# A change to a kernel

A Trainium2 kernel in raw Bass. Each change is traced through the code before it is run; then its result is given, and at the end why.

## The inputs

From the reference program:

~~~python
kernel_name = 'mk_decoder_preln_d2_seqx_r8_2d64e8'
~~~

The reference program's inputs, by name, type and shape:

~~~text
x: float32 [32, 64, 128]
ctx_512: float32 [32, 64, 64]
itok_BxS2xS_0_7: int32 [32, 64, 64]
L0_attn_wq: float32 [128, 128]
L0_attn_bq: float32 [128]
L0_attn_wk: float32 [128, 128]
L0_attn_bk: float32 [128]
L0_attn_wv: float32 [128, 128]
L0_attn_bv: float32 [128]
L0_attn_wo: float32 [128, 128]
L0_attn_bo: float32 [128]
L0_xattn_Wq: float32 [128, 1024]
L0_xattn_Wk: float32 [64, 1024]
L0_xattn_Wv: float32 [64, 1024]
L0_xattn_Wo: float32 [1024, 128]
L0_xattn_bo: float32 [128]
L0_ffn_W1: float32 [128, 32]
L0_ffn_b1: float32 [32]
L0_ffn_W2: float32 [32, 8]
L0_ffn_b2: float32 [8]
L0_ffn_Wa: float32 [8, 128, 512]
L0_ffn_Wb: float32 [8, 512, 128]
L1_attn_Wq: float32 [128, 128]
L1_attn_Wk: float32 [128, 128]
L1_attn_Wv: float32 [128, 128]
L1_attn_Wo: float32 [128, 128]
L1_attn_norm_w: float32 [16]
L1_xattn_proj_in: float32 [8, 256, 128]
L1_xattn_proj_out: float32 [8, 128, 256]
L1_ffn_Wr: float32 [128, 16]
L1_ffn_br: float32 [16]
L1_ffn_W1: float32 [16, 128, 512]
L1_ffn_W3: float32 [16, 128, 512]
L1_ffn_W2: float32 [16, 512, 128]
L1_ffn_gamma: float32 [16, 128]
L1_ffn_beta: float32 [16, 128]
~~~

## The kernel

This version passes the check below. Parts that the changes do not touch are left out, as marked.

~~~python
from contextlib import ExitStack
import numpy as np
import concourse.bass as bass
from concourse import mybir
from concourse.alu_op_type import AluOpType as ALU
ACT = mybir.ActivationFunctionType
AX = mybir.AxisListType
F32 = mybir.dt.float32
I32 = mybir.dt.int32
U32 = mybir.dt.uint32
F32R = mybir.dt.float32r
B, S, D = 32, 64, 128
P = 128
T = B * S // P
EPS = 1e-5
H0, DH0 = 16, 8
HX, DX = 16, 64
CD = 64
JX = HX * CD // P
E0, F0, K0, R0 = 8, 512, 3, 32
H1, D1 = 8, 16
EX, FX = 8, 256
E1, F1, K1 = 16, 512, 2
SLOTS = (K1 * B * S + E1 * (P - 1)) // P
CAP = T * P
SPARE_ROW = E1 * CAP
IDLE = K1 * B * S
CONST_WIDTHS = [P, P + H0, H1, P, P, E1, SLOTS, E1, K1 * T, 1]
G = 4
# ... lines 30 to 35 stand in the diff
ZHALVES = 2 * ZSLOTS
C0, CX, C1 = F0 // P, FX // P, F1 // P
ZONE_LAG, ENS_LAG = 5, 9
ZONE_PART, ENS_PART = E0 * F0 // T, EX * FX // T
class Tally:
    def __init__(self, sem, unit=1):
        self.sem, self.unit, self.n = sem, unit, 0
    def on(self, instruction):
        instruction.then_inc(self.sem, self.unit)
        self.n += self.unit
        return self.n
class NormSemaphores:
    def __init__(self, sem, name):
        self.moments, self.root, self.normed = sem(f"{name}_moments"), sem(f"{name}_root"), sem(f"{name}_normed")
        self.turned, self.moved = sem(f"{name}_turned"), sem(f"{name}_moved")
class Norm:
    def __init__(self, sems, base, buffers, turn, h_of, hT_of, rounds=False):
        self.h, self.stat, self.mv, self.ve, self.rstd = buffers
        self.turn, self.h_of, self.hT_of, self.rounds = turn, h_of, hT_of, rounds
        self.moments, self.root = sems.moments, sems.root
        self.normed, self.turned, self.moved, self.base = sems.normed, sems.turned, sems.moved, base
def build(nc, a, out):
    a = dict(a)
    a["routed_rows"] = nc.dram_tensor("routed_rows", (SPARE_ROW + P, D + 1), F32, kind="Internal").ap()
    a["answers"] = nc.dram_tensor("answers", (IDLE + SLOTS * P, D), F32, kind="Internal").ap()
    ctx = ExitStack()
    with ctx:
        def sem(name):
            return ctx.enter_context(nc.semaphore(name))
        def sb(name, shape, dt=F32, at=None):
            return (at or ctx).enter_context(nc.sbuf_tensor(name, shape, dt))
        def twice(name, shape, dt=F32, at=None):
            return [sb(f"{name}{u}", shape, dt, at) for u in range(2)]
        def row(src, parts=P):
            return src.rearrange("(o n) -> o n", o=1).to_broadcast([parts, src.shape[0]])
        PE, DVE, ACTE, POOL, SP = nc.tensor, nc.vector, nc.scalar, nc.gpsimd, nc.sync
        banks = ctx.enter_context(nc.psum_tensor("banks", [P, 8, 512], F32))
        bank = [banks[:, k, :] for k in range(8)]
        X = sb("X", [P, T, D])
# ... lines 75 to 78 left out
        ident, same_head0, head_of1, causal, before, ids, slot_start, first_rows, places_of, idle_place = (
            consts[:, c:c + w] for c, w in zip(cut, CONST_WIDTHS))
# ... lines 81 to 91 left out
        wpi, wpo = sb("wpi", [P, EX, FX]), sb("wpo", [P, EX, CX, D])
# ... lines 93 to 96 left out
        picked, gate = sb("picked", [P, G, S]), sb("gate", [P, T, EX])
# ... lines 98 to 128 left out
        zslot_w = sb("zslot_w", [P, ZSLOTS], at=w3)
        zx = twice("zx", [P, 2, P], at=w3)
        zhid, zhidT = twice("zhid", [P, F0], at=w3), twice("zhidT", [P, C0, P], at=w3)
        zy, YT = twice("zy", [P, D], at=w3), sb("YT", [P, B * S], at=w3)
        w3.close()
        wz.close()
        w13 = sb("w13", [P, 2, E1 * F1])
        wpi_high, wpi_low = sb("wpi_high", [P, EX, FX]), sb("wpi_low", [P, EX, FX])
        rows = twice("rows", [P, G, K1, D + 1])
        lg, both = sb("lg", [P, G, E1]), sb("both", [P, G, E1])
        hots = [sb(f"hot{k}", [P, G, E1]) for k in range(K1)]
        earlier = sb("earlier", [P, G + 1, E1])
        rk = sb("rk", [P, K1, G])
        best8, best8_at, best8_f = sb("best8", [P, T, 8]), sb("best8_at", [P, G, 8], U32), sb("best8_f", [P, K1, G])
        row_at = sb("row_at", [P, K1, G], U32)
        place = sb("place", [P, G, E1])
        shares = sb("shares", [P, K1, T])
        next_row = sb("next_row", [P, E1])
        ones = sb("ones", [P, P])
        stat4, mv4, ve4, rstd4 = sb("stat4", [P, G, 6]), sb("mv4", [P, G, 2]), sb("ve4", [P, G]), sb("rstd4", [P, G])
        taken8, taken_step = sb("taken8", [1, E1 + 1]), sb("taken_step", [1, E1])
        hT4 = chosen[:].rearrange("p t s -> p (t s)")[:, 0:G * P].bitcast(F32).rearrange("p (t n) -> p t n", t=G)
        size, end, gap, size_i = sb("size", [1, E1]), sb("end", [1, E1]), sb("gap", [1, E1]), sb("size_i", [1, E1], I32)
        slot_ef = sb("slot_ef", [1, SLOTS])
        slot_e, slot_g, slot_row = (sb(n, [1, SLOTS], U32) for n in ("slot_e", "slot_g", "slot_row"))
        w4 = ExitStack()
        kT, qT = twice("kT", [P, P], at=w4), twice("qT", [P, P], at=w4)
        v1 = [sb(f"v1_{u}", [P, H1, 2 * D1], at=w4) for u in range(3)]
        in_hid = [t[:].rearrange("p c n -> p (c n)") for t in ghid]
        q4 = [t[:, 8 * P:12 * P].rearrange("p (s i) -> p s i", s=4) for t in in_hid]
        sm = [t[:, 12 * P:16 * P].rearrange("p (h i) -> p h i", h=H1) for t in in_hid]
        in_weight = weight[:].rearrange("p t k -> p (t k)")
        in_chosen = chosen[:].rearrange("p t k -> p (t k)").bitcast(F32)
# ... lines 162 to 167 stand in the diff
        eps_col = o_tok[0][:, S + 16:S + 17]
        w4.close()
        w6 = ExitStack()
        xg, yn = twice("xg", [P, D + 1], at=w6), [sb(f"yn{u}", [P, D], at=w6) for u in range(ANSWERS)]
        places, answer_at = sb("places", [P, SLOTS], at=w6), [sb(f"answer_at{u}", [P, 1], U32, at=w6) for u in range(ANSWERS)]
        aside, gb = twice("aside", [P, 1], at=w6), twice("gb", [P, 2 * D], at=w6)
        w6.close()
        silu = [t[:, 0, :] for t in ghid]
        prodT = [t[:, 1, :].rearrange("p (c n) -> p c n", n=P) for t in ghid]
        got = w13[:].rearrange("p k f -> p (k f)")[:, 0:T * K1 * D].rearrange("p (t k d) -> p t k d", k=K1, d=D)
        pe_end, dve_end, act_end, pool_end = sem("pe_end"), sem("dve_end"), sem("act_end"), sem("pool_end")
        first_ld, cx_ld, r_ld = Tally(sem("first_loaded"), 16), Tally(sem("cross_weights_loaded"), 16), Tally(sem("router_loaded"), 16)
        a_ld, t_ld = Tally(sem("causal_weights_loaded"), 16), Tally(sem("router1_loaded"), 16)
        zones_ld, ens_ld = Tally(sem("zone_weights_loaded"), 16), Tally(sem("ensemble_weights_loaded"), 16)
        experts_ld, narrow_ld = Tally(sem("expert_weights_loaded"), 16), Tally(sem("expert_second_weights_loaded"), 16)
        g_ld = Tally(sem("gates_loaded"), 16)
        out_st, padded = Tally(sem("stored"), 16), Tally(sem("rows_padded"), 16)
        filled = Tally(sem("filled"))
        folded, fold_moved_v, fold_moved_a = sem("folded"), sem("fold_moved_by_vector"), sem("fold_moved_by_scalar")
        stream_norms, store_norms = NormSemaphores(sem, "stream_norm"), NormSemaphores(sem, "store_norm")
        n0 = Norm(stream_norms, 0, norm_sets[0], bank[0][:, 0:P], lambda n: norm_sets[0][0][n % 2][:], lambda n: hT[n % 2][:])
        n0_added = sem("n0_added")
        q_made, kv_made, parts_made, biased = (sem(n) for n in ("q_made", "kv_made", "map_parts_made", "kv_biased"))
        mapped, sums_made, sums_masked, applied, divided0 = (sem(n) for n in ("mapped", "sums_made", "sums_masked", "applied", "divided0"))
        o_turned0, o_moved0, projected0, streamed0 = (sem(n) for n in ("o_turned0", "o_moved0", "projected0", "streamed0"))
        nx = Norm(stream_norms, T, norm_sets[0], bank[6][:, 0:P], lambda n: norm_sets[0][0][n % 2][:], lambda n: hT[n % 2][:])
        nz = Norm(store_norms, 0, norm_sets[1], bank[6][:, P:2 * P], lambda n: norm_sets[1][0][n % 2][:], lambda n: HT[:, n, :], rounds=True)
        nx_added, nz_added, nz_lowered, nz_pooled = sem("nx_added"), sem("nz_added"), sem("nz_lowered"), sem("nz_pooled")
        keys_in, vals_in = [sem(f"keys_in{u}") for u in range(2)], [sem(f"vals_in{u}") for u in range(2)]
        queried, q_moved, scored, shifted, raised = (sem(n) for n in ("queried", "q_moved", "scored", "shifted", "raised"))
        summed, shared, p_turned, p_moved = (sem(n) for n in ("summed", "shared", "p_turned", "p_moved"))
        mixed, mix_moved, projectedx, streamedx = (sem(n) for n in ("mixed", "mix_moved", "projectedx", "streamedx"))
        wza_rounded, wza_lowered = sem("wza_rounded"), sem("wza_lowered")
        z_step, z_raised, z_hid, z_logits = Tally(sem("zone_step")), sem("zone_raised"), sem("zone_hid"), sem("zone_logits")
        z_tanh, pad_made, z_ranked, z_listed = sem("zone_tanh"), sem("pad_made"), sem("zone_ranked"), sem("zone_slots_listed")
        z_picked, z_widened, z_gated, z_turned, z_moved = (sem(n) for n in ("z_picked", "z_widened", "z_gated", "z_turned", "z_moved"))
        z_narrowed, z_weighed, z_y_turned, z_added = (sem(n) for n in ("z_narrowed", "z_weighed", "z_y_turned", "z_added"))
        z_back, z_streamed = sem("z_back"), sem("z_streamed")
        gate_step = sem("gate_step")
        n1 = Norm(stream_norms, 2 * T, norm_sets[0], bank[3][:, 3 * P:4 * P], lambda n: norm_sets[0][0][n % 2][:], lambda n: hT[n % 2][:])
        ne = Norm(store_norms, T, norm_sets[1], bank[7][:, 0:P], lambda n: norm_sets[1][0][n % 2][:], lambda n: HT[:, n, :], rounds=True)
        ne_lowered = sem("ne_lowered")
        wo1_scaled = sem("wo1_scaled")
        causal_made, qkv_made, qkv_moved, spread, scored1, masked = (sem(n) for n in (
            "causal_made", "qkv_made", "qkv_moved", "spread", "scored1", "masked"))
        mixed1, taken1, squared1, summed1, rooted1, root_spread = (sem(n) for n in (
# ... lines 214 to 220 stand in the diff
        rows_in, affine_in = [sem(f"rows_in{u}") for u in range(2)], [sem(f"affine_in{u}") for u in range(2)]
        answered = [sem(f"answered{u}") for u in range(ANSWERS)]
        x_turned, x_moved, noted, addressed = (sem(n) for n in ("x_turned", "x_moved", "noted", "addressed"))
        gate_up, value_up, gated, product = (sem(n) for n in ("gate_up", "value_up", "gated", "product"))
        h_turned, h_moved, narrowed1 = sem("h_turned"), sem("h_moved"), sem("narrowed1")
        y_moments, y_root, y_centred, y_done = (sem(n) for n in ("y_moments", "y_root", "y_centred", "y_done"))
        arrived = [Tally(sem(f"answers_loaded{i}"), 16) for i in range(PIECES)]
        added = sem("added")
        def run(step, n, count=T):
            if 0 <= n < count:
                step(n)
        def ends(engine, k):
            engine.wait_ge(pe_end, k)
            engine.wait_ge(dve_end, k)
            engine.wait_ge(act_end, k)
            engine.wait_ge(pool_end, k)
        def norm_moments(z, n):
            if n > 1:
                DVE.wait_ge(z.normed, z.base + n - 1)
                DVE.wait_ge(z.moments, 3 * (z.base + n - 1))
            DVE.bn_stats(z.stat[n % 2][:], X[:, n, :]).then_inc(z.moments, 1)
        def norm_gather(z, n):
            DVE.wait_ge(z.moments, 3 * (z.base + n) + 1)
            if n > 1:
                DVE.wait_ge(z.normed, z.base + n - 1)
            DVE.bn_aggr(z.mv[n % 2][:], z.stat[n % 2][:]).then_inc(z.moments, 1)
        def norm_invert(z, n):
            DVE.wait_ge(z.moments, 3 * (z.base + n) + 2)
            if n > 1:
                DVE.wait_ge(z.root, z.base + n - 1)
            DVE.tensor_scalar(z.ve[n % 2][:], z.mv[n % 2][:, 1:2], EPS, None, ALU.add).then_inc(z.moments, 1)
        def norm_root(z, n):
            POOL.wait_ge(z.moments, 3 * (z.base + n + 1))
# ... lines 254 to 256 left out
        def norm_apply(z, n):
# ... lines 258 to 261 left out
            DVE.tensor_scalar(z.h_of(n), X[:, n, :], z.mv[n % 2][:, 0:1], z.rstd[n % 2][:, 0:1],
# ... lines 263 to 268 left out
        def norm_move(z, n):
            ACTE.wait_ge(z.turned, z.base + n + 1)
            dst = z.hT_of(n)
            ACTE.activation(dst.bitcast(F32R) if z.rounds else dst, z.turn, ACT.Copy).then_inc(z.moved, 1)
        zeroed = 4
        def sync_first():
            first_ld.on(SP.dma_start(X[:], a["x"].rearrange("b s d -> (b s) d").rearrange("(t p) d -> p t d", p=P)))
# ... lines 276 to 407 left out
        def lin_stream(n):
            DVE.wait_ge(projected0, n + 1)
            DVE.wait_ge(n0_added, n + 1)
            DVE.tensor_tensor(X[:, n, :], X[:, n, :], bank[6][:, 0:P], ALU.add).then_inc(streamed0, 1)
# ... lines 412 to 435 left out
        def lin_turn_move(n):
# ... lines 437 to 439 left out
            ACTE.activation(oT[n % 2][:], bank[5][:, 0:P], ACT.Copy).then_inc(o_moved0, 1)
# ... lines 441 to 459 left out
        def lin_add(n):
            POOL.wait_ge(n0.normed, n0.base + n + 1)
            POOL.tensor_tensor(X[:, n, :], X[:, n, :], bo0[:], ALU.add).then_inc(n0_added, 1)
# ... lines 463 to 483 left out
        def scalar_fold():
            ends(ACTE, 1)
            ACTE.wait_ge(folded, JX)
            for k in range(2):
                ACTE.activation(wvo[:, 4 * k:4 * k + 4, :], bank[2 + k][:].rearrange("p (j n) -> p j n", j=4), ACT.Copy).then_inc(fold_moved_a, 1)
# ... lines 489 to 556 left out
        def cross_shift(n):
            u = n % 2
            for k in range(2):
# ... lines 560 to 564 left out
                DVE.tensor_reduce(top[u][:, heads], s, AX.X, ALU.max).then_inc(shifted, 1)
# ... lines 566 to 568 left out
        def cross_share(n):
            u = n % 2
            for k in range(2):
# ... lines 572 to 575 left out
                DVE.tensor_reduce(tot[u][:, heads], pr[u][:, heads, :], AX.X, ALU.add).then_inc(summed, 1)
                DVE.wait_ge(summed, 4 * n + 2 * k + 1)
                DVE.reciprocal(tot[u][:, heads], tot[u][:, heads]).then_inc(summed, 1)
        def cross_stream(n):
            DVE.wait_ge(projectedx, n + 1)
            DVE.wait_ge(nx_added, n + 1)
            DVE.tensor_tensor(X[:, n, :], X[:, n, :], bank[7][:, 0:D], ALU.add).then_inc(streamedx, 1)
# ... lines 583 to 593 left out
        def zone_lower(n):
            DVE.wait_ge(nz.moved, nz.base + n + 1)
            DVE.tensor_tensor(HT_low[:, n, :].bitcast(F32R), nz.turn, HT[:, n, :], ALU.subtract).then_inc(nz_lowered, 1)
            DVE.tensor_reduce(pooled[:, 2 * n:2 * n + 2], nz.turn.rearrange("p (b n) -> p b n", b=2), AX.X, ALU.add).then_inc(nz_pooled, 1)
# ... lines 598 to 622 left out
        def cross_raise(n):
            for k in range(2):
                heads = slice(8 * k, 8 * k + 8)
                ACTE.wait_ge(shifted, 4 * n + 2 * k + 2)
                ACTE.activation(pr[n % 2][:, heads, :], pr[n % 2][:, heads, :], ACT.Exp, scale=DX ** -0.5).then_inc(raised, 1)
        def cross_turn_move(n):
            for k in range(2):
# ... lines 630 to 632 left out
                ACTE.activation(prT[n % 2][:, 4 * k:4 * k + 4, :], bank[4 + k][:].rearrange("p (j n) -> p j n", j=4),
                                ACT.Copy).then_inc(p_moved, 1)
        def cross_mix_move(n):
            for b in range(2):
# ... lines 637 to 639 left out
                ACTE.activation(ov[n % 2][:, :, b * S:(b + 1) * S], bank[4 + b][:].rearrange("p (j n) -> p j n", j=JX),
                                ACT.Copy).then_inc(mix_moved, 1)
        def cross_query_move(n):
            for k in range(2):
# ... lines 644 to 646 left out
                ACTE.activation(qx[n % 2][:, 4 * k:4 * k + 4, :], bank[k][:].rearrange("p (j n) -> p j n", j=4),
                                ACT.Copy).then_inc(q_moved, 1)
# ... lines 649 to 658 left out
        def cross_add(n):
            POOL.wait_ge(nx.normed, nx.base + n + 1)
            POOL.tensor_tensor(X[:, n, :], X[:, n, :], box[:], ALU.add).then_inc(nx_added, 1)
        def zone_add(n):
            POOL.wait_ge(nz.normed, nz.base + n + 1)
            POOL.tensor_tensor(X[:, n, :], X[:, n, :], norm_sets[1][0][n % 2][:], ALU.add).then_inc(nz_added, 1)
# ... lines 665 to 761 left out
        def tensor_zones():
# ... lines 763 to 774 left out
            for g in range(GROUPS):
# ... lines 776 to 786 left out
        def zone_move(n):
# ... lines 788 to 790 left out
            ACTE.activation(zhidT[n % 2][:], bank[2 + n % 2][:].rearrange("p (c n) -> p c n", c=C0), ACT.Copy).then_inc(z_moved, 1)
        def zone_weigh(n):
# ... lines 793 to 795 left out
            ACTE.activation(zy[n % 2][:], bank[4 + n % 2][:, 0:D], ACT.Copy, scale=zslot_w[:, n:n + 1]).then_inc(z_weighed, 1)
        def scalar_zones():
# ... lines 798 to 800 left out
            ACTE.activation(rh[:], bank[6][0:R0, 0:B], ACT.Tanh, bias=rb1[:, 0:1], scale=1.0 / S).then_inc(z_tanh, 1)
# ... lines 802 to 811 left out
        def vector_zone_routes():
# ... lines 813 to 834 left out
            z.on(DVE.tensor_reduce(both0[:], hots0[:].rearrange("b k e -> b e k"), AX.X, ALU.add))
# ... lines 836 to 854 left out
            z.on(DVE.tensor_reduce(half_at[:], hots0[:], AX.X, ALU.add))
            DVE.wait_ge(z_raised, 1)
            z.on(DVE.tensor_reduce(one[:], best[:, first3], AX.X, ALU.add))
# ... lines 858 to 877 left out
        def gate_make(g, e, n):
# ... lines 879 to 884 left out
            DVE.tensor_reduce(gate[:, tiles, e:e + 1], picked[:], AX.X, ALU.add).then_inc(gate_step, 1)
        def vector_zones():
# ... lines 887 to 890 left out
            gates = [(g, e) for g in range(GROUPS) for e in range(E0)]
# ... lines 892 to 898 left out
            for g in range(GROUPS):
                tiles = slice(g * G, (g + 1) * G)
                DVE.wait_ge(z_back, g + 1)
                DVE.tensor_tensor(X[:, tiles, :], X[:, tiles, :], bank[g][:].rearrange("p (t d) -> p t d", t=G), ALU.add).then_inc(z_streamed, 1)
# ... lines 903 to 931 left out
        ups, narrows = banks[:, 0:2, :], bank[2]
# ... lines 933 to 937 left out
        TICKS = ENS_FROM + GROUPS * EX + 1
# ... lines 939 to 951 left out
        def expert_at(tick, step):
            n = tick - ENS_FROM
            if 0 <= n < GROUPS * EX:
                step(n // EX, n % EX, n)
# ... lines 956 to 977 left out
        def causal_mix(n):
            PE.wait_ge(masked, n + 1)
            for r in range(2):
                for q in range(4):
                    for b in range(2):
                        h = 2 * q + r
                        m = PE.matmul(mixes1[32 * q:32 * q + 32, b, chunk(r)], v1[n % 3][chunk(b), h, :], sm[n % 2][chunk(b), h, :],
                                      start=True, stop=True)
            m.then_inc(mixed1, 1)
        def causal_sum(n):
            PE.wait_ge(squared1, 2 * n + 2)
            if n > 0:
                PE.wait_ge(divided1, n)
            if n > 1:
                PE.wait_ge(streamed1, n - 1)
            for r in range(2):
                m = PE.matmul(sums1[:, 4 * r:4 * r + 4], sq1[n % 2][:, r].rearrange("p b i -> p (b i)"), pair_mean, start=True, stop=True)
            m.then_inc(summed1, 1)
        def causal_spread_root(n):
            PE.wait_ge(inverted1, n + 1)
            if n > 0:
                PE.wait_ge(streamed1, n)
            for r in range(2):
                for q in range(4):
                    m = PE.matmul(spread1[32 * q:32 * q + 32, r * P:(r + 1) * P], rt1[n % 2][:, 4 * r + q:4 * r + q + 1].to_broadcast([P, 32]),
                                  ident, start=True, stop=True)
            m.then_inc(root_spread, 1)
        def causal_out(n):
            PE.wait_ge(divided1, n + 1)
            PE.wait_ge(rooted1, min(n + 2, T))
            for r in range(2):
                m = PE.matmul(out1, on1[n % 2][:, r].rearrange("p b i -> p (b i)"), wo1[:, r, :], start=(r == 0), stop=(r == 1))
            m.then_inc(projected1, 1)
# ... lines 1011 to 1017 stand in the diff
                    PE.wait_ge(r_step.sem, r_at[g - 1, "chosen"])
                elif g > 1:
                    PE.wait_ge(r_step.sem, r_at[g - 2, "placed"])
            if n > 0:
                PE.wait_ge(ne_lowered, n)
            norm_turn(ne, n)
        def ens_widen(g, e, n):
            if e == 0:
                PE.wait_ge(ne.moved, ne.base + G * (g + 1))
                PE.wait_ge(ne_lowered, G * (g + 1))
            if n == 0:
                PE.wait_ge(wpi_lowered, T)
            for c in range(CX):
                if n > 0:
                    PE.wait_ge(e_raised, CX * (n - 1) + c + 1)
                f, tiles = slice(c * P, (c + 1) * P), slice(g * G, (g + 1) * G)
                PE.matmul(ups[:, c, :], wpi_high[:, e, f].bitcast(F32R), HT[:, tiles, :].bitcast(F32R), start=True, stop=False)
                PE.matmul(ups[:, c, :], wpi_low[:, e, f].bitcast(F32R), HT[:, tiles, :].bitcast(F32R), start=False, stop=False)
                PE.matmul(ups[:, c, :], wpi_high[:, e, f].bitcast(F32R), HT_low[:, tiles, :].bitcast(F32R), start=False, stop=True).then_inc(e_widened, 1)
# ... lines 1037 to 1043 stand in the diff
                                  start=(c == 0), stop=(c == CX - 1))
            m.then_inc(e_narrowed, 1)
        def route_turn(g, half, tick):
            if g > 0:
                PE.wait_ge(r_scored, g)
            if g < 2:
                PE.wait_ge(ne_lowered, through(tick))
                if g > 0:
                    PE.wait_ge(r_step.sem, r_at[g - 1, "placed"])
                if half:
                    PE.wait_ge(r_moved, 2 * g + half)
            else:
                PE.wait_ge(streamed1, T)
            for t in (2 * half, 2 * half + 1) if g < 2 else range(G):
                PE.wait_ge(r_step.sem, r_at[g, "normed"] - G + 1 + t)
                m = PE.transpose(turns_of(g, t), rows[g % 2][:, t, 0, 0:D], ident)
            m.then_inc(r_turned, 1)
        def route_score(g, tick):
            PE.wait_ge(ne_lowered, through(tick))
            PE.wait_ge(r_moved, moves_of[g] + (2 if g < 2 else 1))
            if g > 0:
                PE.wait_ge(r_step.sem, r_at[g - 1, "placed"])
            for t in range(G):
                m = PE.matmul(logits[:, t, :], hT4[:, t, :], wr[:], start=True, stop=True)
            m.then_inc(r_scored, 1)
        def route_rank(g, tick):
            PE.wait_ge(ne_lowered, through(tick))
            PE.wait_ge(r_step.sem, r_at[g, "chosen"])
            PE.matmul(flat(counts), ones[:], flat(earlier[:]), start=True, stop=False)
            PE.matmul(flat(ranks), before, flat(both[:]), start=False, stop=True).then_inc(r_ranked, 1)
        def tensor_layer():
            ends(PE, 4)
            PE.wait_ge(a_ld.sem, a_ld.n)
            PE.wait_ge(filled.sem, filled.n)
# ... lines 1078 to 1082 left out
            for k in range(TICKS):
                g, e = divmod(k - ENS_FROM, EX)
                middle, last = 0 < g < GROUPS - 1, g == GROUPS - 1
# ... lines 1086 to 1090 left out
                expert_at(k, ens_widen)
# ... lines 1092 to 1094 left out
                expert_at(k - 1, ens_narrow)
# ... lines 1096 to 1100 left out
                tile_at(k, ENS_LAG, ens_turn)
                if middle and e == 4:
                    route_score(g - 1, k)
                if middle and e == 6 or last and e == 4:
                    route_rank(g - 1, k)
        def ens_moments(n):
            DVE.wait_ge(streamed1, n + 1)
            norm_moments(ne, n)
            norm_gather(ne, n)
            norm_invert(ne, n)
        def causal_moments(n):
            norm_moments(n1, n)
            norm_gather(n1, n)
            norm_invert(n1, n)
        def causal_mask(n):
            DVE.wait_ge(scored1, n + 1)
            if n > 1:
                DVE.wait_ge(mixed1, n - 1)
            DVE.tensor_tensor(sm[n % 2].rearrange("p (g s) i -> p g s i", g=2), scores1.rearrange("p g (s i) -> p g s i", s=4),
                              causal_half.unsqueeze(1).unsqueeze(1).to_broadcast([P, 2, 4, S]), ALU.mult).then_inc(masked, 1)
        def causal_invert(n):
            DVE.wait_ge(rooted1, n + 1)
            DVE.reciprocal(rt1[n % 2], rt1[n % 2]).then_inc(inverted1, 1)
        def causal_divide(n):
            DVE.wait_ge(root_spread, n + 1)
            DVE.wait_ge(taken1, n + 1)
            if n > 1:
                DVE.wait_ge(projected1, n - 1)
            DVE.tensor_tensor(on1[n % 2].rearrange("p r b i -> p (r b i)"), o1[n % 2].rearrange("p r b i -> p (r b i)"), spread1,
                              ALU.mult).then_inc(divided1, 1)
        def causal_stream(n):
            DVE.wait_ge(projected1, n + 1)
            DVE.tensor_tensor(X[:, n, :], X[:, n, :], out1, ALU.add).then_inc(streamed1, 1)
        def ens_lower(n):
            DVE.wait_ge(ne.moved, ne.base + n + 1)
            DVE.tensor_tensor(HT_low[:, n, :].bitcast(F32R), ne.turn, HT[:, n, :], ALU.subtract).then_inc(ne_lowered, 1)
        def ens_stream(g, e, n):
# ... lines 1138 to 1151 stand in the diff
                z.on(DVE.bn_stats(stat4[:, t, :], X[:, g * G + t, :]))
            for t in range(G):
                DVE.wait_ge(z.sem, z.n - G + 1)
                z.on(DVE.bn_aggr(mv4[:, t, :], stat4[:, t, :]))
            DVE.wait_ge(z.sem, z.n)
            z.on(DVE.tensor_scalar(ve4[:], mv4[:, :, 1], EPS, None, ALU.add))
            r_at[g, "moments"] = z.n
        def route_apply(g):
            z = r_step
            if g > 1:
                DVE.wait_ge(rows_sent, (g - 1) * K1 * G * 16)
                DVE.wait_ge(r_copied, g - 1)
            DVE.wait_ge(r_rooted, g + 1)
            for t in range(G):
                z.on(DVE.tensor_scalar(rows[g % 2][:, t, 0, 0:D], X[:, g * G + t, :], mv4[:, t, 0:1], rstd4[:, t:t + 1],
                                       ALU.subtract, ALU.mult))
            r_at[g, "normed"] = z.n
            z.on(DVE.tensor_copy(rows[g % 2][:, :, :, D], places_of.rearrange("p (t k) -> p t k", k=K1)[:, g * G:(g + 1) * G, :]))
        def route_choose(g):
            z = r_step
            DVE.wait_ge(r_scored, g + 1)
            DVE.wait_ge(z.sem, z.n)
            z.on(DVE.tensor_tensor(lg[:], logits, over_e(br[:]), ALU.add))
            DVE.wait_ge(z.sem, z.n)
            for t in range(G):
                z.on(DVE.max(best8[:, g * G + t, :], lg[:, t, :]))
            for t in range(G):
                DVE.wait_ge(z.sem, z.n - G + 1)
                z.on(DVE.max_index(best8_at[:, t, :], best8[:, g * G + t, :], lg[:, t, :]))
            DVE.wait_ge(z.sem, z.n)
            z.on(DVE.tensor_copy(best8_f[:], best8_at[:, :, 0:K1].rearrange("p t k -> p k t")))
            DVE.wait_ge(z.sem, z.n)
            for k in range(K1):
                z.on(DVE.tensor_tensor(hots[k][:], over_e(ids), best8_f[:, k, :].unsqueeze(2).to_broadcast([P, G, E1]), ALU.is_equal))
# ... lines 1186 to 1191 left out
        def route_place(g):
# ... lines 1193 to 1199 left out
            for k in range(K1):
                DVE.wait_ge(z.sem, z.n - K1 + 1)
                z.on(DVE.tensor_reduce(rk[:, k, :], hots[k][:], AX.X, ALU.add))
# ... lines 1203 to 1208 left out
        def vector_slots(first, count):
# ... lines 1210 to 1233 left out
            z.on(DVE.tensor_reduce(slot_ef[:, 0:count], past, AX.X, ALU.add))
# ... lines 1235 to 1239 left out
            z.on(DVE.tensor_reduce(slot_ef[:, 0:count], past, AX.X, ALU.add))
# ... lines 1241 to 1257 left out
        def vector_layer():
# ... lines 1259 to 1270 left out
            for k in range(TICKS):
                g, e = divmod(k - ENS_FROM, EX)
                middle, last = 0 < g < GROUPS - 1, g == GROUPS - 1
# ... lines 1274 to 1285 left out
                expert_at(k - 1, ens_stream)
# ... lines 1287 to 1299 left out
        def causal_project_move(n):
            u = n % 2
            ACTE.wait_ge(qkv_made, n + 1)
            if n > 1:
                ACTE.wait_ge(spread, n - 1)
                ACTE.wait_ge(scored1, n - 1)
            ACTE.activation(qT[u][:], bank[3][:, 0:P], ACT.Copy).then_inc(qkv_moved, 1)
            ACTE.activation(kT[u][:], bank[3][:, P:2 * P], ACT.Copy).then_inc(qkv_moved, 1)
            if n > 2:
                ACTE.wait_ge(mixed1, n - 2)
            ACTE.activation(v1[n % 3][:, :, 0:D1], bank[3][:, 2 * P:3 * P].rearrange("p (h d) -> p h d", h=H1), ACT.Copy).then_inc(qkv_moved, 1)
        def causal_square(n):
            ACTE.wait_ge(mixed1, n + 1)
            if n > 1:
                ACTE.wait_ge(summed1, n - 1)
                ACTE.wait_ge(divided1, n - 1)
            ACTE.activation(o1[n % 2].rearrange("p r b i -> p b r i"), mixes1.rearrange("p b (r i) -> p b r i", r=2), ACT.Copy).then_inc(taken1, 1)
            ACTE.wait_ge(taken1, n + 1)
            ACTE.activation(sq1[n % 2].rearrange("p r b i -> p (r b i)"), o1[n % 2].rearrange("p r b i -> p (r b i)"), ACT.Square).then_inc(squared1, 1)
            ACTE.wait_ge(squared1, 2 * n + 1)
            flat_sq = sq1[n % 2].rearrange("p r b i -> p (r b i)")
            ACTE.activation(flat_sq, flat_sq, ACT.Relu, bias=is_sum[:, 2:3]).then_inc(squared1, 1)
        def causal_root(n):
            ACTE.wait_ge(summed1, n + 1)
            if n > 1:
                ACTE.wait_ge(root_spread, n - 1)
            ACTE.activation(rt1[n % 2], sums1, ACT.Sqrt, scale=EPS, bias=eps_col).then_inc(rooted1, 1)
        wpi_f, wpi_hf, wpi_lf = (w[:].rearrange("p e f -> p (e f)") for w in (wpi, wpi_high, wpi_low))
        def ens_round(n):
            part = slice(n * ENS_PART, (n + 1) * ENS_PART)
            ACTE.activation(wpi_hf[:, part].bitcast(F32R), wpi_f[:, part], ACT.Copy).then_inc(wpi_rounded, 1)
        def ens_raise(g, e, n):
            for c in range(CX):
                ACTE.wait_ge(e_widened, CX * n + c + 1)
# ... lines 1334 to 1339 stand in the diff
                ACTE.wait_ge(r_scored, g)
            tiles = slice(2 * half, 2 * half + 2) if g < 2 else slice(0, G)
            turned = bank[7][:, P:3 * P] if g < 2 else bank[6]
            ACTE.activation(hT4[:, tiles, :], turned.rearrange("p (t n) -> p t n", n=P), ACT.Copy).then_inc(r_moved, 1)
        def route_copy(g):
            ACTE.wait_ge(r_step.sem, r_at[g, "normed"])
            if g > 1:
                ACTE.wait_ge(rows_sent, (g - 1) * K1 * G * 16)
            ACTE.activation(rows[g % 2][:, :, 1, 0:D], rows[g % 2][:, :, 0, 0:D], ACT.Copy).then_inc(r_copied, 1)
        def scalar_layer():
            ends(ACTE, 4)
            ACTE.preload_act_table(ACT.Sqrt)
            ACTE.wait_ge(a_ld.sem, a_ld.n)
            ACTE.wait_ge(filled.sem, filled.n)
            ACTE.wait_ge(ens_ld.sem, ens_ld.n)
            ACTE.wait_ge(causal_made, 9)
            for k in range(TICKS):
                g, e = divmod(k - ENS_FROM, EX)
                middle, last = 0 < g < GROUPS - 1, g == GROUPS - 1
                tile_at(k, 2, causal_project_move)
                run(ens_round, k)
                expert_at(k, ens_raise)
                tile_at(k, 4, causal_square)
                tile_at(k, 5, causal_root)
                tile_at(k, 1, causal_norm_move)
                if middle and e in (2, 3):
                    route_move(g - 1, e - 2)
                if last and e == 1:
                    route_move(g - 1)
# ... lines 1369 to 1374 stand in the diff
            POOL.wait_ge(qkv_moved, 3 * n + 1)
            if n > 1:
                POOL.wait_ge(scored1, n - 1)
            POOL.tensor_tensor(q4[u], qT[u][:].unsqueeze(1).to_broadcast([P, 4, P]),
                               quarter_of.unsqueeze(2).to_broadcast([P, 4, P]), ALU.mult).then_inc(spread, 1)
        def ens_remainder(n):
# ... lines 1381 to 1386 stand in the diff
                POOL.wait_ge(r_step.sem, r_at[g - 1, "normed"])
            POOL.tensor_tensor(rstd4[:], ve4[:], neghalf[:, 0:G], ALU.pow).then_inc(r_rooted, 1)
        def route_send(g, tiles=range(G)):
            POOL.wait_ge(r_step.sem, r_at[g, "placed"] - 1)
            POOL.wait_ge(r_copied, g + 1)
            for t in tiles:
                for k in range(K1):
                    POOL.indirect_dma_start(a["routed_rows"], bass.IndirectOffsetOnAxis(ap=row_at[:, k, t:t + 1], axis=0),
                                            rows[g % 2][:, t, k, :], None).then_inc(rows_sent, 16)
        def pool_causal_tables():
            h = head_of1.rearrange("p (q r) -> p r q", r=2)
            POOL.tensor_tensor(causal_half, causal[:, 0:S], causal[:, S:P], ALU.add).then_inc(causal_made, 1)
            POOL.tensor_tensor(quarter_of, head_of1[:, 0:4], head_of1[:, 4:8], ALU.add).then_inc(causal_made, 1)
            POOL.tensor_tensor(pairs_of, h[:, 0, :], h[:, 1, :], ALU.add).then_inc(causal_made, 1)
            POOL.tensor_tensor(is_sum[:, 1:3], h[:, 1, 0:2], h[:, 1, 2:4], ALU.add).then_inc(causal_made, 1)
            POOL.wait_ge(causal_made, 4)
            POOL.tensor_tensor(is_sum[:, 0:1], is_sum[:, 1:2], is_sum[:, 2:3], ALU.add).then_inc(causal_made, 1)
            POOL.wait_ge(causal_made, 5)
            POOL.tensor_scalar(is_sum[:, 3:4], is_sum[:, 0:1], 1.0 / D1 - 1.0 / D1 / EPS, 1.0 / D1 / EPS, ALU.mult, ALU.add).then_inc(causal_made, 1)
            POOL.tensor_scalar(is_sum[:, 2:3], is_sum[:, 0:1], -1.0, None, ALU.mult).then_inc(causal_made, 1)
            POOL.tensor_scalar(eps_col, neghalf[:, 0:1], -2.0 * EPS, None, ALU.mult).then_inc(causal_made, 1)
            POOL.wait_ge(causal_made, 6)
            POOL.tensor_tensor(pair_mean, pairs_of, is_sum[:, 3:4].to_broadcast([P, 4]), ALU.mult).then_inc(causal_made, 1)
        def pool_values():
            ends(POOL, 4)
            for v in v1:
                filled.on(POOL.memset(v[:], 1.0))
        def pool_layer():
            POOL.wait_ge(ens_ld.sem, ens_ld.n)
            POOL.wait_ge(padded.sem, padded.n)
            for k in range(TICKS):
                g, e = divmod(k - ENS_FROM, EX)
                tile_at(k, 0, lambda n: norm_root(n1, n))
                tile_at(k, 2, causal_spread)
                tile_at(k, 8, lambda n: norm_root(ne, n))
                run(ens_remainder, k)
                if 0 < g < GROUPS and e == 0:
# ... lines 1424 to 1429 stand in the diff
            return engine.value_load(table[0:1, n:n + 1], min_val=0, max_val=last)
        def expert_of(engine, kind, n):
            return zone_numbers(engine, kind, slot_e, n, 1, (E1 - 1) * F1)[0]
        def slots_listed(engine, n):
            if n == 0:
                engine.wait_ge(r_step.sem, r_at["slots", 0])
            if n == WHOLE:
                engine.wait_ge(r_step.sem, r_at["slots", WHOLE])
        def slot_turn(n):
            u = n % 2
            PE.wait_ge(rows_in[u], 16 * (n // 2 + 1))
            if n > 1:
# ... lines 1442 to 1448 stand in the diff
            PE.wait_ge(x_moved, n + 1)
            if n > 1:
                PE.wait_ge(product, n - 1)
            PE.matmul(bank[2 * u][:], hT[u][:], w13[:, 0, bass.ds(e, F1)], start=True, stop=True).then_inc(gate_up, 1)
            PE.matmul(bank[2 * u + 1][:], hT[u][:], w13[:, 1, bass.ds(e, F1)], start=True, stop=True).then_inc(value_up, 1)
        def slot_turn_hidden(n):
            PE.wait_ge(product, n + 1)
# ... lines 1456 to 1462 stand in the diff
        def slot_narrow(n, e):
            PE.wait_ge(h_moved, n + 1)
            if n > 0:
                PE.wait_ge(y_centred, n)
            for c in range(C1):
                m = PE.matmul(bank[5][:, 0:D], prodT[n % 2][:, c, :], narrow_mem[:, bass.ds(e + c * D, D)], start=(c == 0), stop=(c == C1 - 1))
            m.then_inc(narrowed1, 1)
        def tensor_experts():
            last = GROUPS - 1
            PE.wait_ge(experts_ld.sem, experts_ld.n)
            PE.wait_ge(narrow_ld.sem, narrow_ld.n)
            e = {}
            for m in range(SLOTS + 5):
                run(lambda n: slot_narrow(n, e[n]), m - 4, SLOTS)
                run(slot_turn, m - 1, SLOTS)
                if 0 <= m - 2 < SLOTS:
                    slots_listed(PE, m - 2)
                    e[m - 2] = expert_of(PE, mybir.EngineType.PE, m - 2)
                run(slot_turn_hidden, m - 3, SLOTS)
                if m == 2:
                    route_turn(last, 0, TICKS)
                run(lambda n: slot_widen(n, e[n]), m - 2, SLOTS)
                if m == 3:
                    route_score(last, TICKS)
                if m == 4:
                    route_rank(last, TICKS)
        def slot_x_move(n):
            ACTE.wait_ge(x_turned, n + 1)
            if n > 1:
                ACTE.wait_ge(value_up, n - 1)
            ACTE.activation(hT[n % 2][:], bank[2 * (n % 2)][:, 0:P], ACT.Copy).then_inc(x_moved, 1)
        def slot_gate(n):
            ACTE.wait_ge(gate_up, n + 1)
            if n > 1:
                ACTE.wait_ge(h_turned, n - 1)
            else:
                ACTE.wait_ge(e_narrowed, GROUPS * EX)
            ACTE.activation(silu[n % 2], bank[2 * (n % 2)][:], ACT.Silu).then_inc(gated, 1)
        def slot_hidden_move(n):
# ... lines 1502 to 1504 left out
            ACTE.activation(prodT[n % 2], bank[4][:].rearrange("p (c n) -> p c n", c=C1), ACT.Copy).then_inc(h_moved, 1)
        def scalar_experts():
            last = GROUPS - 1
# ... lines 1508 to 1551 left out
        def vector_experts():
            last = GROUPS - 1
# ... lines 1554 to 1583 left out
        def pool_experts():
            last = GROUPS - 1
# ... lines 1586 to 1594 left out
        def slot_load(n):
# ... lines 1596 to 1598 left out
            if n == 0:
                SP.wait_ge(rows_sent, (GROUPS - 1) * K1 * G * 16)
            if n == WHOLE:
                SP.wait_ge(rows_sent, GROUPS * K1 * G * 16)
# ... lines 1603 to 1626 left out
        def sync_answers():
# ... lines 1628 to 1630 left out
            for i in range(PIECES):
                SP.wait_ge(added, 2 * PIECE * (i + 1))
                out_st.on(SP.dma_start(o_view[:, piece(i), :], X[:, piece(i), :]))
# ... lines 1634 to 1645 left out
        def vector_answers():
# ... lines 1647 to 1655 left out
            for i in range(PIECES):
                DVE.wait_ge(arrived[i].sem, 16)
                for k in range(K1):
                    for t in range(i * PIECE, (i + 1) * PIECE):
                        if k:
                            DVE.wait_ge(added, done - PIECE + 1)
                        DVE.scalar_tensor_tensor(out=X[:, t, :], in0=got[:, t, k, :], scalar=shares[:, k, t:t + 1], in1=X[:, t, :],
# ... lines 1663 to 1709 left out
~~~

## The check

Each version is built for the chip and then run in the instruction-level simulator with its race detector on. The run must end, and the outputs must be finite and agree with the reference within bounds. A version can fail by a data race, a semaphore race, a deadlock, NaN or inf, wrong values, a read of memory that it has not written, or a refusal by the build. The simulator fills memory that was never written with NaN and refuses most reads of bytes that still belong to an earlier tile.

## Change 1, to the kernel above

~~~diff
--- before.py
+++ after.py
@@ -30,6 +30,7 @@
 GROUPS = T // G
 WHOLE = -(-((GROUPS - 1) * G * P * K1 - E1 * (P - 1)) // P)
 PIECE = 2
+BY_DVE = G - 1
 ANSWERS = 4
 PIECES = T // PIECE
 ZSLOTS = (K0 * B + E0) // 2
@@ -162,6 +163,7 @@
         sq1, o1, on1 = ([m.rearrange("p (r b i) -> p r b i", r=2, b=2) for m in two] for two in (
             (in_weight[:, 0:2 * P], in_chosen[:, 4 * P:6 * P]), (in_weight[:, 2 * P:4 * P], in_chosen[:, 6 * P:8 * P]),
             (in_weight[:, 4 * P:6 * P], picked[:].rearrange("p t k -> p (t k)"))))
+        scaled = [in_weight[:, 6 * P:7 * P], in_weight[:, 7 * P:8 * P]]
         rt1 = [m[:] for m in twice("rt1_", [P, H1], at=w4)]
         causal_half = o_tok[0][:, 0:S]
         quarter_of, pairs_of, is_sum, pair_mean = (o_tok[0][:, S + 4 * k:S + 4 * k + 4] for k in range(4))
@@ -214,7 +216,8 @@
             "mixed1", "taken1", "squared1", "summed1", "rooted1", "root_spread"))
         inverted1, divided1, projected1, streamed1 = (sem(n) for n in ("inverted1", "divided1", "projected1", "streamed1"))
         wpi_rounded, wpi_lowered = sem("wpi_rounded"), sem("wpi_lowered")
-        e_widened, e_raised, e_narrowed, e_streamed = (sem(n) for n in ("e_widened", "e_raised", "e_narrowed", "e_streamed"))
+        e_widened, e_raised, e_narrowed, e_streamed, e_scaled, e_added = (sem(n) for n in (
+            "e_widened", "e_raised", "e_narrowed", "e_streamed", "e_scaled", "e_added"))
         rows_sent, r_scored, r_raised, r_ranked, r_copied = (sem(n) for n in ("rows_sent", "r_scored", "r_raised", "r_ranked", "r_copied"))
         r_rooted, r_turned, r_moved = sem("r_rooted"), sem("r_turned"), sem("r_moved")
         r_step = Tally(sem("route_step"))
@@ -1011,7 +1014,9 @@
         def ens_turn(n):
             g, e = divmod(2 * n + ENS_LAG - ENS_FROM, EX)
             if g > 0:
-                PE.wait_ge(r_moved, 2 * (g - 1) + (e > 2) + (e >= 3))
+                moves = 2 * (g - 1) + (2 if e > 2 else 0)
+                if moves:
+                    PE.wait_ge(r_moved, moves)
                 if e > 6:
                     PE.wait_ge(r_step.sem, r_at[g - 1, "placed"])
                 elif e > 4:
@@ -1037,7 +1042,8 @@
         def ens_narrow(g, e, n):
             PE.wait_ge(e_raised, CX * n + CX)
             if n > 0:
-                PE.wait_ge(e_streamed, G * n)
+                PE.wait_ge(e_streamed, BY_DVE * n)
+                PE.wait_ge(e_scaled, n)
             for j in range(G):
                 for c in range(CX):
                     m = PE.matmul(narrows[:, j * P:(j + 1) * P], ghid[e % 2][:, c, j * P:(j + 1) * P], wpo[:, e, c, :],
@@ -1138,14 +1144,15 @@
             DVE.wait_ge(e_narrowed, n + 1)
             DVE.wait_ge(streamed1, G * (g + 1))
             if n > 0:
-                DVE.wait_ge(e_streamed, G * n)
-            for j in range(G):
+                DVE.wait_ge(e_streamed, BY_DVE * n)
+            for j in range(BY_DVE):
                 t = g * G + j
                 DVE.scalar_tensor_tensor(out=X[:, t, :], in0=narrows[:, j * P:(j + 1) * P], scalar=gate[:, t, e:e + 1], in1=X[:, t, :],
                                          op0=ALU.mult, op1=ALU.add).then_inc(e_streamed, 1)
         def route_begin(g):
             z = r_step
-            DVE.wait_ge(e_streamed, G * EX * (g + 1))
+            DVE.wait_ge(e_streamed, BY_DVE * EX * (g + 1))
+            DVE.wait_ge(e_added, EX * (g + 1))
             if g > 0:
                 DVE.wait_ge(z.sem, z.n)
             for t in range(G):
@@ -1334,6 +1341,12 @@
                 if n > 1 and c == 0:
                     ACTE.wait_ge(e_narrowed, n - 1)
                 ACTE.activation(ghid[n % 2][:, c, :], ups[:, c, :], ACT.Relu).then_inc(e_raised, 1)
+        def ens_scale(g, e, n):
+            t = g * G + BY_DVE
+            ACTE.wait_ge(e_narrowed, n + 1)
+            if n > 1:
+                ACTE.wait_ge(e_added, n - 1)
+            ACTE.activation(scaled[n % 2], narrows[:, BY_DVE * P:], ACT.Copy, scale=gate[:, t, e:e + 1]).then_inc(e_scaled, 1)
         def route_move(g, half=0):
             ACTE.wait_ge(r_turned, moves_of[g] + half + 1)
             if g > 0:
@@ -1369,6 +1382,7 @@
                 tile_at(k, ENS_LAG, lambda n: norm_move(ne, n))
                 if middle and e == 3 or last and e == 2:
                     route_copy(g - 1)
+                expert_at(k - 1, ens_scale)
             ACTE.preload_act_table(ACT.Silu)
         def causal_spread(n):
             u = n % 2
@@ -1381,6 +1395,13 @@
             part = slice(n * ENS_PART, (n + 1) * ENS_PART)
             POOL.wait_ge(wpi_rounded, n + 1)
             POOL.tensor_tensor(wpi_lf[:, part].bitcast(F32R), wpi_f[:, part], wpi_hf[:, part], ALU.subtract).then_inc(wpi_lowered, 1)
+        def ens_add(g, e, n):
+            t = g * G + BY_DVE
+            POOL.wait_ge(e_scaled, n + 1)
+            POOL.wait_ge(streamed1, G * (g + 1))
+            if n > 0:
+                POOL.wait_ge(e_added, n)
+            POOL.tensor_tensor(X[:, t, :], X[:, t, :], scaled[n % 2], ALU.add).then_inc(e_added, 1)
         def route_root(g):
             POOL.wait_ge(r_step.sem, r_at[g, "moments"])
             if g > 0:
@@ -1424,6 +1445,7 @@
                     route_root(g - 1)
                 if 1 < g < GROUPS and e < G:
                     route_send(g - 2, (e,))
+                expert_at(k - 1, ens_add)
                 if g == GROUPS - 1 and e == 5:
                     route_send(g - 1)
         def number_of(engine, table, n, last):
@@ -1442,7 +1464,8 @@
                 PE.wait_ge(gated, n - 1)
             else:
                 PE.wait_ge(e_raised, GROUPS * EX * CX)
-                PE.wait_ge(e_streamed, GROUPS * EX * G)
+                PE.wait_ge(e_streamed, GROUPS * EX * BY_DVE)
+                PE.wait_ge(e_scaled, GROUPS * EX)
             PE.transpose(bank[2 * u][:, 0:P], xg[u][:, 0:D], ident).then_inc(x_turned, 1)
         def slot_widen(n, e):
             u = n % 2
@@ -1456,7 +1479,7 @@
             if n > 0:
                 PE.wait_ge(h_moved, n)
             else:
-                PE.wait_ge(e_streamed, GROUPS * EX * G)
+                PE.wait_ge(e_streamed, GROUPS * EX * BY_DVE)
             for c in range(C1):
                 m = PE.transpose(bank[4][:, c * P:(c + 1) * P], silu[n % 2][:, c * P:(c + 1) * P], ident)
             m.then_inc(h_turned, 1)
~~~

### Trace

1. Hunks in order.
   - `BY_DVE = G - 1`, so 3.
   - `scaled`: two [P, 128] views of `in_weight`, columns 6P:7P and 7P:8P.
   - New semaphores `e_scaled` and `e_added`.
   - `ens_turn`: the `r_moved` count is rewritten and a zero wait dropped.
   - `ens_narrow`: waits `e_streamed` at 3n and `e_scaled` at n.
   - `ens_stream`: three tiles in place of four, with its own wait at 3n.
   - `route_begin`: waits `e_streamed` at 24(g+1) and `e_added` at 8(g+1).
   - `ens_scale`: ScalarE reads bank 2 columns 3P:4P into `scaled[n % 2]`, called at `expert_at(k - 1, ...)`.
   - `ens_add`: Pool adds `scaled` into `X[:, t, :]`, t = 4g+3, called late in the Pool tick.
   - `slot_turn` and `slot_turn_hidden`: final counts changed.

2. `ens_turn`. The old value was `2 * (g - 1) + (e > 2) + (e >= 3)`; for integer e both terms turn true at 3, giving 0 or 2. The new expression is equal, and only a wait at 0 disappears. Nothing changes.

3. Counts. With GROUPS = 4 and EX = 8, n runs 0..31. `e_streamed` rises by 3 per n and ends at 96 = `GROUPS * EX * BY_DVE`. `e_scaled` ends at 32. `ens_narrow(n)` waits for 3n and n, so both readers of bank 2 have finished with n-1 before PE overwrites it. `slot_turn` takes both final counts. `slot_turn_hidden` drops the fourth tile, but PE has already passed the `e_scaled` wait in `slot_turn(0)`, earlier in its own stream.

4. The space for `scaled`. Existing views end at 6P of `in_weight`. The allocation of `weight` is left out, so whether it has 8P columns cannot be read directly. T*S = 1024 = 8P would match the `chosen` views. Earlier use of these columns lies before `ends(ACTE, 4)`, as far as the printed lines show.

5. Reuse of `scaled`. `ens_scale(2)` waits `e_added` >= 1, so the add of n = 0 has read buffer 0. `ens_add(n)` waits `e_scaled` >= n+1. Each buffer is ordered both ways. The engines are legal too: ScalarE reads PSUM and writes SBUF, while Pool touches only SBUF.

6. Does the Pool write of X tile 4g+3 race with DVE's norm reading it? For g = 0, `ens_add` waits `e_scaled` 1, which follows `e_narrowed` 1, then `e_raised`, then `e_widened`. PE's `ens_widen` at e = 0 waited `ne.moved` >= base+4, which requires tile 3 to be normalised. `causal_stream(3)` is covered by `POOL.wait_ge(streamed1, G * (g + 1))`. Successive adds wait for `e_added` n. The tile is ordered.

7. Bank 2 now has two readers. After `e_narrowed` n+1, DVE reads columns 0:3P and ScalarE reads 3P:4P, across all partitions, and no wait separates them. The Trainium skill's PSUM page says that reads by two engines in the same bank and quadrant at once collide on the chip, disjoint columns included. Whether the check's detector counts read against read is not shown. This remains a possible B.

8. Program order on Pool at the group boundary. The loop body of a tick reads, in order:
   `if 0 < g < GROUPS and e == 0: route_root(g - 1)`
   `if 1 < g < GROUPS and e < G: route_send(g - 2, (e,))`
   `expert_at(k - 1, ens_add)`
   Let k = ENS_FROM + j.
   - j = 0: `expert_at(k - 1)` gives -1, so no add.
   - j = 1: `ens_add` n = 0.
   - j = 7: n = 6, after which `e_added` can reach 7.
   - j = 8: g = 1, e = 0, so `route_root(0)` comes first, and only then `ens_add` with n = 7.

9. What does `route_root(0)` need? `POOL.wait_ge(r_step.sem, r_at[g, "moments"])` with g = 0. That value is `z.n` taken after the four `bn_stats`, four `bn_aggr` and the `tensor_scalar` of `route_begin(0)`. All are DVE instructions issued after the new `DVE.wait_ge(e_added, EX * (g + 1))`, which is 8 for g = 0. The only increment of `e_added` is the `tensor_tensor` in `ens_add`, one per n. Eight needs n = 7.

10. Can anything break this circle?
    - Pool stands at `route_root(0)` until `r_step` reaches the moments.
    - DVE stands at `route_begin(0)` with `e_added` at 7.
    - `ens_add(7)` lies behind `route_root(0)` in Pool's stream. A wait blocks the instructions behind it, and the GpSimd queue is strict FIFO.

    The first `bn_stats` of `route_begin(0)` is behind DVE's wait, so `r_step` cannot get there by another group either. The call of `route_begin` is in left-out lines, but its tick does not matter: its wait needs n = 7 wherever it is placed.

11. Could the old code have had the same cycle? There `route_begin(0)` waited only for DVE's own `e_streamed` at 32, with no Pool work in it. `route_root` early in the tick was harmless, and the cycle is new. Groups 1 and 2 would repeat it at j = 16 and 24. The last group's root lies in left-out lines after `pool_layer`, where add 31 has already been issued.

12. ScalarE order. `ens_scale` at the end of a tick waits for `e_narrowed` of n = k-1-ENS_FROM, and PE's narrow for that n needs `ens_raise` of the same n, issued a tick earlier on ScalarE. No cycle appears there.

13. Weighing. The circle between Pool's `route_root(0)`, DVE's `route_begin(0)` and Pool's `ens_add(7)` is certain on every schedule. The shared reads of bank 2 begin earlier, but they count only if the detector treats two reads as a conflict. The forecast is a deadlock at the first group boundary.

Verdict before the run: it deadlocks (chance of passing: 2 in 100).

### Result

The version failed with a data race.

~~~text
PsumBankConflict: PSUM bank conflict (core 0): Activation READ(banks) and the earlier DVE READ(banks) both use PSUM bank 2, partitions 0-31, and nothing orders them: the earlier instruction is DVE instruction #823 and engine Activation is only synchronized with DVE instructions through #819.
Prior Instruction I-9631 : DVE TensorScalarPtr out=[dt.float32@X_set+256:[[2048, 128], [1, 128]]] in=[dt.float32@banks_set+1280:[[4096, 128], [1, 128]], dt.float32@gate_set+16:[[128, 128], [1, 1]], dt.float32@X_set+256:[[2048, 128], [1, 128]]] op0=AluOpType.mult reverse0=False op1=AluOpType.add reverse1=False apply_transpose=False is_tensor_scalar_addr=False is_scalar_tensor_tensor=True is_tensor_tensor_scan=False negate_second_output=False  update:S[e_streamed]++1
Current Instruction I-12194 : ACT Activation wait:S[e_narrowed]>=1 out=[dt.float32@weight_set+768:[[1024, 128], [1, 128]]] in=[dt.float32@banks_set+1408:[[4096, 128], [1, 128]], 0, dt.float32@gate_set+24:[[128, 128], [1, 1]], 0] func=ActivationFunctionType.Copy  update:S[e_scaled]++1
~~~

## Trying a fix

Step 7 found it: Activation I-12194 is `ens_scale` of n = 0, DVE I-9631 (#823) is `ens_stream`, j = 2, both on bank 2. `ens_scale` must wait for `e_streamed`. Steps 8 to 10 also hold, so `ens_add` must precede `route_root`.

~~~diff
--- before.py
+++ after.py
@@ -1345,4 +1345,5 @@
             t = g * G + BY_DVE
             ACTE.wait_ge(e_narrowed, n + 1)
+            ACTE.wait_ge(e_streamed, BY_DVE * (n + 1))
             if n > 1:
                 ACTE.wait_ge(e_added, n - 1)
@@ -1442,9 +1443,9 @@
                 tile_at(k, 8, lambda n: norm_root(ne, n))
                 run(ens_remainder, k)
+                expert_at(k - 1, ens_add)
                 if 0 < g < GROUPS and e == 0:
                     route_root(g - 1)
                 if 1 < g < GROUPS and e < G:
                     route_send(g - 2, (e,))
-                expert_at(k - 1, ens_add)
                 if g == GROUPS - 1 and e == 5:
                     route_send(g - 1)
~~~

The scalar read of `narrows` now follows all three DVE reads of n, and `ens_narrow` of n + 1 waits for `e_scaled`, so the next DVE read follows it. Add 7 is issued before `route_root(0)`, opening the circle. The risk is a new circle through left-out DVE lines: tile work likely stands before `ens_stream`, and `route_begin` after it. The order of the unseen calls is the main doubt. Chance of passing: 85 in 100.

The patched version passed the check.

The run bears out that with both hunks the reads of bank 2 are ordered and the kernel ends; it was not run on a chip. Neither hunk was run alone. The patch cures both faults and gives up the overlap of the two engines' reads of `narrows`; a wait of DVE's `ens_stream` for `e_scaled` would order them too. The forecast's placing of DVE calls guessed at left-out lines.

## Why change 1 failed

The rule is in the message and in the Trainium skill's PSUM page: two engines in one bank and quadrant at once collide, reads against reads and disjoint columns included. By that page an overlap on a chip raises `PSUM_COLLISION` and mostly gives wrong data. That overlap was not run on a chip. In the same ensemble steps the earlier kernel had only DVE reading the bank, after PE.

The circle's rule is that a wait holds back all that stands behind it in its engine's stream, so an increment must not stand behind a wait that needs it.

The trace in hindsight. Step 7 found the pair and its missing wait, then left it as "Whether the check's detector counts read against read is not shown". The PSUM page counts read against read as a collision, so it should have been taken as a fault of the change from n = 0 on, even with the detector's rule unprinted.

Step 13 ranked wrongly, and its clause that the reads "count only if the detector treats two reads as a conflict" is false of the chip. The conflict arises at n = 0, while the circle needs `e_added` at 8, which is n = 7 and the first group boundary. The trace itself said the reads "begin earlier", yet forecast the later fault.

The circle of steps 8 to 10 holds by the printed lines, but no run reached it: the failing run stopped at the reads, and the patched version no longer has it, since `ens_add` now precedes `route_root`.

Step 12 looked only for cycles in ScalarE's order and did not return to the bank.

To carry over. When a change gives part of a PSUM bank's evacuation to a second engine in the same 32-partition quadrant, look for waits, direct or through other engines, that order the two readers against each other, not only each reader against TensorE. If a deadlock is found too, compare the trip at which each fault first occurs.
